# A change to a kernel

A Trainium2 kernel in raw Bass. Each change is traced through the code before it is run; then its result is given, and at the end why.

## The inputs

From the reference program:

~~~python
kernel_name = 'mk_seq_preln_d1_jaxref_r8_008e20'
~~~

The reference program's inputs, by name, type and shape:

~~~text
L0_attn_x: float32 [32, 256, 128]
L0_attn_W_in: float32 [512, 128]
L0_attn_conv_w: float32 [256, 1, 4]
L0_attn_conv_b: float32 [256]
L0_attn_W_gate: float32 [96, 256]
L0_attn_W_delta: float32 [256, 64]
L0_attn_delta_bias: float32 [256]
L0_attn_A_log: float32 [256, 16]
L0_attn_D: float32 [256]
L0_attn_W_out: float32 [128, 256]
L0_ffn_gate_w: float32 [8, 128]
L0_ffn_w_gate: float32 [8, 128, 176]
L0_ffn_w_up: float32 [8, 128, 176]
L0_ffn_w_down: float32 [8, 176, 128]
L0_ffn_sw_gate: float32 [128, 352]
L0_ffn_sw_up: float32 [128, 352]
L0_ffn_sw_down: float32 [352, 128]
~~~

## The kernel

This version passes the check below. Parts that the changes do not touch are left out, as marked.

~~~python
from contextlib import ExitStack
import concourse.bass as bass
from concourse import mybir
ALU = mybir.AluOpType
ACT = mybir.ActivationFunctionType
AX = mybir.AxisListType
F32 = mybir.dt.float32
F32R = mybir.dt.float32r
P = 128
SEQS, T, DIM = 32, 256, 128
HIDDEN, STATES, RANK, TAPS = 256, 16, 64, 4
HALVES = HIDDEN // P
TILES = T // P
GS = 4
CB = P // GS
JB = P // CB
SG = STATES // GS
GROUPS = HALVES * SG
GATES = RANK + 2 * STATES
EXPERTS, WIDTH, SHARED = 8, 176, 352
ROUTED = EXPERTS * WIDTH
FEATURES = ROUTED + SHARED
RCHUNKS = ROUTED // P
CHUNKS = -(-FEATURES // P)
# ... lines 25 to 27 left out
COMBS = -(-RCHUNKS // 2)
PARTS = 2
PRODUCTS = ((0, 0), (1, 0), (0, 1))
EPS = 1e-5
# ... lines 32 to 39 stand in the diff
    return list(range(2 * i, min(2 * i + 2, RCHUNKS)))
def build(nc, x, W_in, conv_w, conv_b, W_gate, W_delta, delta_bias, A_log, Dskip, W_out,
          gate_w, w_gate, w_up, w_down, sw_gate, sw_up, sw_down, out):
    with ExitStack() as ctx:
        def sb(name, shape, dt=F32):
            return ctx.enter_context(nc.sbuf_tensor(name, shape, dt))
        def sem(name):
            return ctx.enter_context(nc.semaphore(name))
# ... lines 48 to 61 left out
        gate_staged = state[:].rearrange("p b j t -> p (b j t)")[:, 0:FEATURES]
        up_staged = read[:].rearrange("p b j t -> p (b j t)")[:, 0:FEATURES]
        taps = sb("taps", [P, HALVES, TAPS])
        conv_bias = sb("conv_bias", [P, HALVES])
        delta_b = sb("delta_b", [P, HALVES])
# ... lines 67 to 74 left out
        wout = sb("wout", [P, HALVES, DIM])
        router = sb("router", [DIM, EXPERTS])
        ffn_gate = [sb(f"ffn_gate{i}", [DIM, FEATURES], F32R) for i in range(PARTS)]
# ... lines 78 to 83 stand in the diff
        x_in = [sb(f"x_in{i}", [P, TILES, DIM]) for i in range(RX)]
        stats1 = sb("stats1", [P, TILES, 6])
        stats2 = sb("stats2", [P, TILES, 6])
        mean_var = sb("mean_var", [P, 2 * TILES, 2])
# ... lines 88 to 91 left out
        xn = sb("xn", [P, TILES, DIM])
        xnT_parts = [sb(f"xnT_part{i}", [DIM, TAPS - 1 + T], F32R) for i in range(PARTS)]
        u = [sb(f"u{i}", [P, HALVES, T]) for i in range(2)]
# ... lines 95 to 100 stand in the diff
        inject = sb("inject", [P, RI, JB, T])
        y_gated = sb("y_gated", [P, HALVES, T])
        x1 = [sb(f"x1_{i}", [P, TILES, DIM]) for i in range(2)]
        xn2 = sb("xn2", [P, TILES, DIM])
        xn2T_parts = [[sb(f"xn2T{b}_part{i}", [DIM, T], F32R) for i in range(PARTS)] for b in range(2)]
        logit = sb("logit", [P, TILES, EXPERTS])
        ahead = sb("ahead", [P, TILES * EXPERTS, 2, EXPERTS])
        top = sb("top", [P, TILES])
        shifted = sb("shifted", [P, TILES, EXPERTS])
# ... lines 110 to 116 left out
        result = [sb(f"result{i}", [P, TILES, DIM]) for i in range(2)]
        decay_ps = ctx.enter_context(nc.psum_tensor("decay_ps", [P, 2, JB, T], F32))
        banks = [ctx.enter_context(nc.psum_tensor(f"work{i}_ps", [P, 512], F32)) for i in range(3)]
# ... lines 120 to 139 stand in the diff
        consts = sem("consts")
        ffn_loaded = sem("ffn_loaded")
        ffn_high = sem("ffn_high")
        ffn_ready = sem("ffn_ready")
        prep = sem("prep")
        prep_a = sem("prep_a")
        turned = sem("turned")
        weights_ready = sem("weights_ready")
        decay_zero = sem("decay_zero")
        x_loaded = [sem(f"x_loaded{i}") for i in range(RX)]
        stats_done = sem("stats_done")
        ln1_var = sem("ln1_var")
        ln2_var = sem("ln2_var")
        ln_small = sem("ln_small")
# ... lines 154 to 156 left out
        ln2_done = sem("ln2_done")
        xnT_mm = sem("xnT_mm")
        xnT_high = sem("xnT_high")
        xnT_low = sem("xnT_low")
# ... lines 161 to 163 left out
        gate_done = sem("gate_done")
        g_mm = sem("g_mm")
        g_done = sem("g_done")
# ... lines 167 to 169 left out
        z_mm = sem("z_mm")
# ... lines 171 to 180 stand in the diff
        decay_done = sem("decay_done")
# ... lines 182 to 185 left out
        y_taken = sem("y_taken")
        proj_mm = sem("proj_mm")
        x1_done = sem("x1_done")
        xn2T_mm = sem("xn2T_mm")
        xn2T_high = sem("xn2T_high")
        xn2T_low = sem("xn2T_low")
        logit_mm = sem("logit_mm")
        rank_steps = sem("rank_steps")
        tied_done = sem("tied_done")
        rank_done = sem("rank_done")
        shifted_done = sem("shifted_done")
# ... lines 197 to 203 left out
        h_done = sem("h_done")
        cb_mm = sem("cb_mm")
        hc_done = sem("hc_done")
        down_mm = sem("down_mm")
        result_done = sem("result_done")
# ... lines 209 to 235 left out
        def count(value):
            return max(value, 0)
        def steps(body):
            for k in range(-2, SEQS + 3):
                body(k, lambda lag, k=k: 0 <= k + lag < SEQS)
# ... lines 241 to 247 stand in the diff
        def _(sp):
# ... lines 249 to 341 left out
        def _(act):
# ... lines 343 to 355 left out
            def body(k, on):
                f = k - 2
                def silu(m):
                    r, at = rows(ORDER[m]), CHUNKS * f + m
                    act.wait_ge(gu_mm, at + 1)
                    act.wait_ge(h_done, count(at - 2))
                    act.activation(g_silu[m % 3][0:r, :], banks[BANK[m]][0:r, 0:T], ACT.Silu).then_inc(silu_done, 1)
                def decays(n, q):
                    half, g = divmod(q, SG)
                    at = GROUPS * n + q
                    act.wait_ge(rep_in[half], 16 * JB * (n + 1))
                    act.wait_ge(state_done, count(at - 1))
                    for j in range(JB):
                        col = (g * HALVES + half) * JB + j
                        last = act.activation(decay_ps[:, at % 2, j, 1:T], rep[n % 2][:, half * JB + j, 0, 1:T], ACT.Exp,
                                              scale=neg_a[:, col:col + 1])
                    last.then_inc(decay_done, 1)
                if on(1) or on(-2):
                    act.preload_act_table_set("silu_and_others")
                if on(1):
                    n = k + 1
                    act.wait_ge(conv_mm, n + 1)
                    act.wait_ge(sum_done, count(GROUPS * (n - 2) + SG + 1))
                    for half in range(HALVES):
                        last = act.activation(u[n % 2][:, half, :], conv_ps[:, half * T:(half + 1) * T], ACT.Silu,
                                              bias=conv_bias[:, half:half + 1])
# ... lines 382 to 387 stand in the diff
                    act.wait_ge(bc_out, 16 * n)
# ... lines 389 to 398 stand in the diff
                    act.copy(ffn_up[0][:], up_staged).then_inc(ffn_high, 1)
                if on(1) or on(0) or on(-2):
                    act.preload_act_table_set("exp_and_others")
                if on(-2):
                    act.wait_ge(shifted_done, f + 1)
                    act.activation(expd[:], shifted[:], ACT.Exp).then_inc(expd_done, 1)
                if on(0):
                    decays(k, 2)
# ... lines 407 to 433 stand in the diff
                    if on(-1):
# ... lines 435 to 457 stand in the diff
                    act.wait_ge(gate_mm, n + 1)
                    act.wait_ge(y_taken, count(HALVES * (n - 1)))
                    act.activation(gate[n % 2][:].rearrange("p c t -> p (c t)"), gate_ps[:],
# ... lines 461 to 471 stand in the diff
                    act.wait_ge(xnT_mm, n)
                    for j in range(TILES):
                        last = act.activation(xn[:, j, :], x_in[n % RX][:, j, :], ACT.Identity, scale=rstd[:, j:j + 1],
                                              bias=shift[:, j:j + 1])
                    last.then_inc(ln1_done, 1)
                if on(-1):
                    n = k - 1
                    act.wait_ge(ln_shift, k + 3)
                    act.wait_ge(xn2T_mm, n)
                    for j in range(TILES):
                        last = act.activation(xn2[:, j, :], x1[n % 2][:, j, :], ACT.Identity,
# ... lines 483 to 490 stand in the diff
                    act.wait_ge(gate_mm, n)
                    act.copy(xnT_parts[0][:, TAPS - 1:], xnT_ps).then_inc(xnT_high, 1)
                if on(-1):
                    n = k - 1
                    act.wait_ge(xn2T_mm, n + 1)
# ... lines 496 to 502 left out
        def _(dve):
            for part in xnT_parts:
                dve.memset(part[:, 0:TAPS - 1].bitcast(F32), 0.0).then_inc(prep, 1)
# ... lines 506 to 511 stand in the diff
                    dve.tensor_scalar(wconv_rows[:, half, tap, :], win_rows[:, half, :],
# ... lines 513 to 518 stand in the diff
                                turned_ps[:, half, :]).then_inc(weights_ready, 1)
            dve.wait_ge(prep_a, 1)
            dve.tensor_copy(router[:], banks[0][:, 0:EXPERTS]).then_inc(weights_ready, 1)
            dve.tensor_copy(conv_bias[:], turned_vectors[:, 0:HALVES]).then_inc(weights_ready, 1)
            dve.tensor_copy(delta_b[:], turned_vectors[:, HALVES:2 * HALVES]).then_inc(weights_ready, 1)
# ... lines 524 to 537 left out
            def body(k, on):
                f = k - 2
                def scan(q):
                    at = GROUPS * k + q
                    dve.wait_ge(decay_done, at + 1)
                    dve.wait_ge(inject_done, at + 1)
                    dve.wait_ge(read_done, count(at - RS + 1))
                    dve.tensor_tensor_scan(state[:, at % RS].rearrange("p j t -> p (j t)"),
                                           decay_ps[:, at % 2].rearrange("p j t -> p (j t)"),
                                           inject[:, at % RI].rearrange("p j t -> p (j t)"), 0.0,
                                           ALU.mult, ALU.add).then_inc(state_done, 1)
                def gated_up(m):
                    r, at = rows(ORDER[m]), CHUNKS * f + m
                    dve.wait_ge(silu_done, at + 1)
                    dve.wait_ge(down_mm, count(at - CHUNKS + 1))
                    dve.tensor_tensor(features[0:r, ORDER[m], :], g_silu[m % 3][0:r, :], banks[BANK[m]][0:r, T:2 * T],
                                      ALU.mult).then_inc(h_done, 1)
                def weigh(i):
                    chunks = comb_chunks(i)
                    to = features[:, chunks[0]:chunks[-1] + 1, :].rearrange("p c t -> p (c t)")
                    dve.wait_ge(cb_mm, COMBS * f + i + 1)
                    dve.wait_ge(h_done, CHUNKS * f + NSH + chunks[-1] + 1)
                    dve.tensor_tensor(to, to, banks[COMB_BANK[i]][:, 0:len(chunks) * T], ALU.mult).then_inc(hc_done, 1)
                def take_y(n, half):
                    dve.wait_ge(sum_done, GROUPS * n + SG * (half + 1))
# ... lines 563 to 650 stand in the diff
                                      ALU.add).then_inc(rank_done, 1)
                    dve.wait_ge(expd_done, f + 1)
                    dve.tensor_reduce(total[:], expd[:], AX.X, ALU.add).then_inc(comb_steps, 1)
                    dve.wait_ge(rank_done, f + 1)
                    dve.scalar_tensor_tensor(out=picked[:].rearrange("p j e -> p (j e)"), in0=rank_ps, scalar=1.5,
                                             in1=expd[:].rearrange("p j e -> p (j e)"), op0=ALU.is_lt,
# ... lines 657 to 665 stand in the diff
                    dve.scalar_tensor_tensor(out=comb_ps, in0=picked[:], scalar=SCALE,
                                             in1=inv_ps.unsqueeze(2).broadcast_to([P, TILES, EXPERTS]), op0=ALU.mult,
                                             op1=ALU.mult).then_inc(comb_steps, 1)
                    dve.wait_ge(comb_steps, 6 * f + 6)
                    dve.wait_ge(combT_mm, f)
                    dve.tensor_copy(comb_parts[:, :, 0:EXPERTS], comb_ps).then_inc(comb_split, 1)
                    dve.wait_ge(comb_split, 2 * f + 1)
# ... lines 673 to 724 stand in the diff
                    pe.transpose(turned_ps[:, half, tap * P:(tap + 1) * P], wconv_rows[:, half, tap, :], ident[:])
                pe.transpose(turned_ps[:, 2, cols], win_rows[:, HALVES + half, :], ident[:])
                pe.transpose(turned_ps[:, 2, (2 + half) * P:(3 + half) * P], wout_rows[:, cols], ident[:])
                pe.transpose(turned_ps[:, 3, half * P:half * P + GATES], wgate_rows[:, cols],
# ... lines 729 to 735 left out
            def body(k, on):
                f = k - 2
                def sum_states(n, q):
                    half, g = divmod(q, SG)
                    at = GROUPS * n + q
                    if g == 0:
                        pe.matmul(y_ps, skip[:, half, :], u[n % 2][:, half, :], start=True, stop=False,
                                  skip_group_check=True)
                    pe.wait_ge(read_done, at + 1)
                    for j in range(JB):
                        last = pe.matmul(y_ps[j * CB:(j + 1) * CB, :], sum_sel[:], read[:, at % RR, j, :],
                                         start=False, stop=(g == SG - 1), skip_group_check=True)
                    last.then_inc(sum_done, 1)
                def gate_up(m, n):
                    chunk, r, bank = ORDER[m], rows(ORDER[m]), banks[BANK[m]]
                    for side, weights in enumerate((ffn_gate, ffn_up)):
                        for w, d in PRODUCTS:
                            last = pe.matmul(bank[0:r, side * T:(side + 1) * T],
                                             weights[w][:, chunk * P:chunk * P + r], xn2T_parts[n % 2][d][:],
                                             start=(w + d == 0), stop=(d == 1))
                    last.then_inc(gu_mm, 1)
                def taken(m):
                    return CHUNKS * f + m + 1
                def spread_comb(i):
                    pe.wait_ge(combT_done, f + 1)
                    for at, chunk in enumerate(comb_chunks(i)):
                        last = pe.matmul(banks[COMB_BANK[i]][:, at * T:(at + 1) * T], csel[:, chunk * P:(chunk + 1) * P],
                                         combT[:], start=True, stop=True)
                    last.then_inc(cb_mm, 1)
                def down(m):
# ... lines 766 to 771 left out
                    for j in range(TILES):
                        last = pe.matmul(down_ps[:, j * DIM:(j + 1) * DIM], features[0:r, chunk, j * P:(j + 1) * P],
# ... lines 774 to 776 left out
                if on(1):
                    n = k + 1
                    pe.wait_ge(u_done, n + 1)
                    for half in range(HALVES):
# ... lines 781 to 824 stand in the diff
                    pe.wait_ge(comb_split, 2 * f + 2)
# ... lines 826 to 836 stand in the diff
                    if on(1):
                        pe.wait_ge(dd_done, k + 2)
# ... lines 839 to 855 stand in the diff
                                             xnT_parts[d][:, TAPS - 1:], start=(w + d == 0), stop=(d == 1))
                    last.then_inc(gate_mm, 1)
                if on(0):
# ... lines 859 to 867 stand in the diff
                        pe.wait_ge(result_done, f)
# ... lines 869 to 948 stand in the diff
        'L0_ffn_w_up', 'L0_ffn_w_down', 'L0_ffn_sw_gate', 'L0_ffn_sw_up', 'L0_ffn_sw_down']
# ... lines 950 to 964 left out
~~~

## The check

Each version is built for the chip and then run in the instruction-level simulator with its race detector on. The run must end, and the outputs must be finite and agree with the reference within bounds. A version can fail by a data race, a semaphore race, a deadlock, NaN or inf, wrong values, a read of memory that it has not written, or a refusal by the build. The simulator fills memory that was never written with NaN and refuses most reads of bytes that still belong to an earlier tile.

## Change 1, to the kernel above

~~~diff
--- before.py
+++ after.py
@@ -32,8 +32,9 @@
 SCALE = 2.5
 LOW = 32
 RX, RI, RS, RR = 5, 4, 3, 3
-BANK = [2, 0, 2, 1, 0, 0, 1, 2, 0, 1, 2, 0, 1, 2]
-COMB_BANK = [0, 2, 0, 2, 0, 2]
+BANK = [0, 2, 1, 0, 2, 1, 0, 2, 0, 2, 1, 0, 2, 1]
+EARLY = 8
+COMB_BANK = [2, 0, 2, 0, 2, 0]
 def rows(chunk):
     return P if chunk < CHUNKS - 1 else LAST
 def comb_chunks(i):
@@ -78,6 +79,8 @@
         ffn_up = [sb(f"ffn_up{i}", [DIM, FEATURES], F32R) for i in range(PARTS)]
         ffn_down = sb("ffn_down", [P, CHUNKS, DIM])
         ident = sb("ident", [P, P])
+        neg_ident = sb("neg_ident", [P, P])
+        neg_one = sb("neg_one", [P, 1])
         sum_sel = sb("sum_sel", [P, CB])
         before = sb("before", [P, EXPERTS, EXPERTS])
         csel = sb("csel", [LOW + EXPERTS, ROUTED], F32R)
@@ -95,6 +98,8 @@
         gate = [sb(f"gate{i}", [P, HALVES, T]) for i in range(2)]
         g_sb = sb("g_sb", [GATES, T])
         z_e = sb("z_e", [P, HALVES, T])
+        z_w = sb("z_w", [P, HALVES, T])
+        z_kept = sb("z_kept", [P, HALVES, T])
         z_relu = sb("z_relu", [P, HALVES, T])
         dd = sb("dd", [P, HALVES, 2, T])
         bc = [sb(f"bc{i}", [P, 2, SG, T]) for i in range(2)]
@@ -120,20 +125,21 @@
         acc_ps = ctx.enter_context(nc.psum_tensor("acc_ps", [P, 512], F32))
         y_ps = acc_ps[:, 0:T]
         down_ps = acc_ps[:, T:2 * T]
-        conv_ps = banks[0]
-        g_ps = banks[0][0:GATES, 0:T]
-        xn2T_ps = banks[0][:, 0:T]
-        gate_ps = banks[1]
-        combT_ps = banks[1][0:LOW + EXPERTS, 0:T]
-        proj_ps = banks[2][:, 0:TILES * DIM]
-        z_ps = banks[2][:].rearrange("p (c t) -> p c t", c=HALVES)
-        xnT_ps = banks[2][:, 0:T]
-        logit_ps = banks[1][:, 0:16].rearrange("p (j e) -> p j e", j=TILES)
-        rank_ps = banks[1][:, 16:32]
-        picked_sum_ps = banks[1][:, 32:34]
-        inv_ps = banks[1][:, 34:36]
-        comb_ps = banks[1][:, 48:64].rearrange("p (j e) -> p j e", j=TILES)
-        equal_ps = banks[1][:, 128:256]
+        z_ps = banks[0][:].rearrange("p (c t) -> p c t", c=HALVES)
+        gate_ps = banks[0]
+        conv_ps = banks[1]
+        g_ps = banks[1][0:GATES, 0:T]
+        proj_ps = banks[1][:, 0:TILES * DIM]
+        delta_ps = banks[1][:].rearrange("p (c t) -> p c t", c=HALVES)
+        xnT_ps = banks[1][:, 0:T]
+        xn2T_ps = banks[1][:, 0:T]
+        combT_ps = banks[2][0:LOW + EXPERTS, 0:T]
+        logit_ps = banks[2][:, 0:16].rearrange("p (j e) -> p j e", j=TILES)
+        rank_ps = banks[2][:, 16:32]
+        picked_sum_ps = banks[2][:, 32:34]
+        inv_ps = banks[2][:, 34:36]
+        comb_ps = banks[2][:, 48:64].rearrange("p (j e) -> p j e", j=TILES)
+        equal_ps = banks[2][:, 128:256]
         bc_dram = nc.dram_tensor("bc_rows", (GS, 2, SG, T), F32).ap()
         w_loaded = sem("w_loaded")
         ident_steps = sem("ident_steps")
@@ -171,10 +177,10 @@
         z_abs_done = sem("z_abs_done")
         z_exp_done = sem("z_exp_done")
         z_one_done = sem("z_one_done")
-        z_lost_done = sem("z_lost_done")
+        z_relu_done = sem("z_relu_done")
+        z_kept_done = sem("z_kept_done")
         z_log_done = sem("z_log_done")
-        z_sum_done = sem("z_sum_done")
-        delta_done = sem("delta_done")
+        delta_mm = sem("delta_mm")
         du_done = sem("du_done")
         dd_done = sem("dd_done")
         rep_in = [sem(f"rep_in{i}") for i in range(HALVES)]
@@ -241,7 +247,7 @@
         turned_ps = decay_ps[:].rearrange("p w (g h) t -> p (w g) (h t)", h=2)
         turned_vectors = banks[0][:, 16:16 + 3 * HALVES]
         turned_a = banks[0][:, 32:32 + HALVES * JB * SG]
-        HIGH_STEPS = 4 * HALVES + 6 + HALVES
+        HIGH_STEPS = 4 * HALVES + 7 + HALVES
         WEIGHT_STEPS = HIGH_STEPS + 3 * HALVES
         block = ctx.enter_context(nc.Block())
         @block.sync
@@ -382,6 +388,7 @@
                     last.then_inc(u_done, 1)
                 if on(-2):
                     silu(0)
+                    silu(1)
                 if on(1):
                     n = k + 1
                     act.wait_ge(g_mm, n + 1)
@@ -389,10 +396,8 @@
                     act.wait_ge(z_mm, n)
                     act.copy(g_sb[:], g_ps).then_inc(g_done, 1)
                 if on(-2):
-                    silu(1)
-                    silu(2)
-                    silu(3)
-                    silu(4)
+                    for m in range(2, EARLY):
+                        silu(m)
                 if on(1) and not on(0):
                     act.wait_ge(ffn_loaded, 16 * len(ffn_loads))
                     act.copy(ffn_gate[0][:], gate_staged).then_inc(ffn_high, 1)
@@ -407,27 +412,33 @@
                 if on(1):
                     n = k + 1
                     act.wait_ge(z_mm, n + 1)
-                    act.wait_ge(delta_done, n)
+                    act.wait_ge(delta_mm, n)
                     for half in range(HALVES):
                         last = act.activation(z_e[:, half, :], z_ps[:, half, :], ACT.Abs, bias=delta_b[:, half:half + 1])
                     last.then_inc(z_abs_done, 1)
                     for half in range(HALVES):
-                        act.activation(z_relu[:, half, :], z_ps[:, half, :], ACT.Relu, bias=delta_b[:, half:half + 1])
+                        last = act.activation(z_relu[:, half, :], z_ps[:, half, :], ACT.Relu,
+                                              bias=delta_b[:, half:half + 1])
+                    last.then_inc(z_relu_done, 1)
                     act.wait_ge(z_abs_done, n + 1)
                     act.activation(z_e[:], z_e[:], ACT.Exp, scale=-1.0).then_inc(z_exp_done, 1)
                     act.wait_ge(z_exp_done, n + 1)
-                    act.activation(z_ps, z_e[:], ACT.Identity, bias=1.0).then_inc(z_one_done, 1)
-                if on(0):
-                    decays(k, 3)
+                    act.activation(z_w[:], z_e[:], ACT.Identity, bias=1.0).then_inc(z_one_done, 1)
+                    act.wait_ge(z_one_done, n + 1)
+                    act.activation(z_kept[:], z_w[:], ACT.Identity, bias=neg_one[:, 0:1]).then_inc(z_kept_done, 1)
                 if on(-2):
                     act.wait_ge(combT_mm, f + 1)
                     act.wait_ge(cb_mm, COMBS * f)
                     act.copy(combT[:], combT_ps).then_inc(combT_done, 1)
                 if on(0):
+                    decays(k, 3)
                     decays(k, 4)
-                    decays(k, 5)
+                if on(2) or on(-1) or on(1):
+                    act.preload_act_table_set("natural_log")
+                if on(1):
+                    n = k + 1
+                    act.activation(z_w[:], z_w[:], ACT.Ln).then_inc(z_log_done, 1)
                 if on(2) or on(-1):
-                    act.preload_act_table_set("natural_log")
                     act.wait_ge(ln_shift, k + 2)
                     if on(2):
                         act.wait_ge(ln1_var, TILES * (k + 3))
@@ -435,23 +446,19 @@
                         act.wait_ge(ln2_var, TILES * k)
                     act.activation(log_var[:], mean_var[:, :, 1], ACT.Ln, bias=eps[:, 0:1]).then_inc(ln_small, 1)
                     act.activation(neg_mean[:], mean_var[:, :, 0], ACT.Copy, scale=-1.0).then_inc(ln_small, 1)
-                if on(1):
-                    n = k + 1
-                    act.wait_ge(z_lost_done, n + 1)
-                    act.activation(z_ps, z_ps, ACT.Ln).then_inc(z_log_done, 1)
                 if on(1) or on(-2):
                     act.preload_act_table_set("silu_and_others")
                 if on(-2):
-                    silu(5)
-                    silu(6)
+                    silu(EARLY)
+                    silu(EARLY + 1)
                 if on(1):
                     n = k + 1
                     act.wait_ge(du_done, n + 1)
                     for half in range(HALVES):
                         act.wait_ge(rep_in[half], 16 * JB * n)
-                    act.copy(dd[:, :, 0, :], z_ps).then_inc(dd_done, 1)
-                if on(-2):
-                    for m in range(7, CHUNKS):
+                    act.copy(dd[:, :, 0, :], delta_ps).then_inc(dd_done, 1)
+                if on(-2):
+                    for m in range(EARLY + 2, CHUNKS):
                         silu(m)
                 if on(1):
                     n = k + 1
@@ -461,11 +468,14 @@
                                    ACT.Silu).then_inc(gate_done, 1)
                 if on(2) or on(-1):
                     act.preload_act_table_set("exp_and_others")
+                if on(0):
+                    decays(k, 5)
+                    decays(k, 6)
                 if on(2) or on(-1):
                     act.wait_ge(ln_small, 2 * (k + 3))
                     act.activation(rstd[:], log_var[:], ACT.Exp, scale=-0.5).then_inc(ln_rstd, 1)
                 if on(0):
-                    decays(k, 6)
+                    decays(k, 7)
                 if on(2):
                     n = k + 2
                     act.wait_ge(ln_shift, k + 3)
@@ -483,8 +493,6 @@
                                               scale=rstd[:, TILES + j:TILES + j + 1],
                                               bias=shift[:, TILES + j:TILES + j + 1])
                     last.then_inc(ln2_done, 1)
-                if on(0):
-                    decays(k, 7)
                 if on(2):
                     n = k + 2
                     act.wait_ge(xnT_mm, n + 1)
@@ -506,6 +514,7 @@
             dve.memset(comb_parts[:].bitcast(F32), 0.0).then_inc(prep, 1)
             dve.memset(mean_var[:], 1.0).then_inc(prep, 1)
             dve.memset(eps[:], EPS).then_inc(prep, 1)
+            dve.memset(neg_one[:], -1.0).then_inc(prep, 1)
             dve.wait_ge(w_loaded, 16 * len(setup_loads))
             for half in range(HALVES):
                 for tap in range(TAPS):
@@ -513,6 +522,7 @@
                                       taps[:, half, tap:tap + 1], None, ALU.mult).then_inc(prep, 1)
             dve.wait_ge(consts, 5)
             dve.tensor_copy(csel[:], csel_rows).then_inc(weights_ready, 1)
+            dve.tensor_scalar(neg_ident[:], ident[:], -1.0, None, ALU.mult).then_inc(weights_ready, 1)
             dve.wait_ge(turned, 1)
             for half in range(HALVES):
                 dve.tensor_copy(wconv[0][:, half, :, :].rearrange("d k h -> d (k h)"),
@@ -563,88 +573,44 @@
                     dve.wait_ge(proj_mm, n)
                     dve.wait_ge(gate_done, n + 1)
                     dve.tensor_tensor(y_gated[:, half, :], y_ps, gate[n % 2][:, half, :], ALU.mult).then_inc(y_taken, 1)
+                def chunks(*ms):
+                    if on(-2):
+                        for m in ms:
+                            gated_up(m)
                 if on(0):
                     scan(0)
-                if on(-2):
-                    dve.wait_ge(logit_mm, f + 1)
-                    dve.tensor_copy(logit[:], logit_ps).then_inc(rank_steps, 1)
-                    dve.tensor_reduce(top[:], logit_ps, AX.X, ALU.max).then_inc(rank_steps, 1)
-                    gated_up(0)
-                    dve.wait_ge(rank_steps, 4 * f + 2)
-                    dve.tensor_tensor(shifted[:], logit_ps, top[:].unsqueeze(2).broadcast_to([P, TILES, EXPERTS]),
-                                      ALU.subtract).then_inc(shifted_done, 1)
-                    theirs = logit[:].unsqueeze(2).broadcast_to([P, TILES, EXPERTS, EXPERTS])
-                    mine = logit_ps.unsqueeze(3).broadcast_to([P, TILES, EXPERTS, EXPERTS])
-                    dve.tensor_tensor(equal_ps.rearrange("p (j e o) -> p j e o", j=TILES, e=EXPERTS), theirs, mine,
-                                      ALU.is_equal).then_inc(rank_steps, 1)
-                    dve.tensor_tensor(ahead[:, :, 0, :].rearrange("p (j e) o -> p j e o", j=TILES), theirs, mine,
-                                      ALU.is_gt).then_inc(rank_steps, 1)
+                chunks(0, 1)
                 if on(-1):
                     take_y(k - 1, 1)
-                if on(-2):
-                    dve.wait_ge(rank_steps, 4 * f + 4)
-                    dve.tensor_tensor(ahead[:, :, 1, :].rearrange("p (j e) o -> p j e o", j=TILES),
-                                      equal_ps.rearrange("p (j e o) -> p j e o", j=TILES, e=EXPERTS),
-                                      before[:].unsqueeze(1).broadcast_to([P, TILES, EXPERTS, EXPERTS]),
-                                      ALU.mult).then_inc(tied_done, 1)
+                chunks(2)
                 if on(-3):
                     n = k - 3
                     dve.wait_ge(down_mm, CHUNKS * (n + 1))
                     dve.wait_ge(stored[n % 2], 16 * (n // 2))
                     dve.tensor_tensor(result[n % 2][:].rearrange("p j d -> p (j d)"), down_ps,
                                       x1[n % 2][:].rearrange("p j d -> p (j d)"), ALU.add).then_inc(result_done, 1)
+                chunks(3, 4)
+                if on(0):
+                    scan(1)
+                chunks(5)
                 if on(2):
                     n = k + 2
                     dve.wait_ge(x_loaded[n % RX], 16 * (n // RX + 1))
                     for j in range(TILES):
                         last = dve.bn_stats(stats1[:, j, :], x_in[n % RX][:, j, :])
                     last.then_inc(stats_done, 1)
-                if on(-2):
-                    gated_up(1)
+                chunks(6, 7)
                 if on(2):
                     n = k + 2
                     dve.wait_ge(stats_done, n + 1 + count(k - 1))
                     dve.wait_ge(ln_small, 2 * (k + 2))
                     for j in range(TILES):
                         dve.bn_aggr(mean_var[:, j, :], stats1[:, j, :]).then_inc(ln1_var, 1)
-                if on(-2):
-                    gated_up(2)
-                if on(0):
-                    scan(1)
-                if on(-2):
-                    gated_up(3)
                 if on(-1):
                     n = k - 1
                     dve.wait_ge(proj_mm, n + 1)
                     dve.tensor_tensor(x1[n % 2][:].rearrange("p j d -> p (j d)"), proj_ps,
                                       x_in[n % RX][:].rearrange("p j d -> p (j d)"), ALU.add).then_inc(x1_done, 1)
-                if on(-2):
-                    gated_up(4)
-                if on(-1):
-                    n = k - 1
-                    dve.wait_ge(x1_done, n + 1)
-                    for j in range(TILES):
-                        last = dve.bn_stats(stats2[:, j, :], x1[n % 2][:, j, :])
-                    last.then_inc(stats_done, 1)
-                    dve.wait_ge(stats_done, min(k + 3, SEQS) + n + 1)
-                    dve.wait_ge(ln_small, 2 * (k + 2))
-                    for j in range(TILES):
-                        dve.bn_aggr(mean_var[:, TILES + j, :], stats2[:, j, :]).then_inc(ln2_var, 1)
-                if on(1) and not on(0):
-                    dve.wait_ge(ffn_high, PARTS)
-                    dve.tensor_tensor(ffn_gate[1][:], gate_staged, ffn_gate[0][:].bitcast(F32),
-                                      ALU.subtract).then_inc(ffn_ready, 1)
-                    dve.tensor_tensor(ffn_up[1][:], up_staged, ffn_up[0][:].bitcast(F32),
-                                      ALU.subtract).then_inc(ffn_ready, 1)
-                if on(0):
-                    scan(2)
-                if on(1):
-                    n = k + 1
-                    dve.wait_ge(z_one_done, n + 1)
-                    dve.scalar_tensor_tensor(out=z_e[:], in0=z_ps, scalar=1.0, in1=z_e[:], op0=ALU.subtract,
-                                             op1=ALU.subtract).then_inc(z_lost_done, 1)
-                if on(0):
-                    scan(3)
                 if on(-2):
                     dve.wait_ge(tied_done, f + 1)
                     dve.tensor_reduce(rank_ps, ahead[:].rearrange("p r w o -> p r (w o)"), AX.X,
@@ -657,9 +623,29 @@
                                              op1=ALU.mult).then_inc(comb_steps, 1)
                     dve.wait_ge(comb_steps, 6 * f + 2)
                     dve.tensor_reduce(picked_sum_ps, picked[:], AX.X, ALU.add).then_inc(comb_steps, 1)
+                if on(-1):
+                    n = k - 1
+                    dve.wait_ge(x1_done, n + 1)
+                    for j in range(TILES):
+                        last = dve.bn_stats(stats2[:, j, :], x1[n % 2][:, j, :])
+                    last.then_inc(stats_done, 1)
+                if on(-2):
                     dve.wait_ge(comb_steps, 6 * f + 3)
                     dve.scalar_tensor_tensor(out=denom[:], in0=total[:], scalar=1e-20, in1=picked_sum_ps, op0=ALU.mult,
                                              op1=ALU.add).then_inc(comb_steps, 1)
+                if on(-1):
+                    n = k - 1
+                    dve.wait_ge(stats_done, min(k + 3, SEQS) + n + 1)
+                    dve.wait_ge(ln_small, 2 * (k + 2))
+                    for j in range(TILES):
+                        dve.bn_aggr(mean_var[:, TILES + j, :], stats2[:, j, :]).then_inc(ln2_var, 1)
+                if on(1) and not on(0):
+                    dve.wait_ge(ffn_high, PARTS)
+                    dve.tensor_tensor(ffn_gate[1][:], gate_staged, ffn_gate[0][:].bitcast(F32),
+                                      ALU.subtract).then_inc(ffn_ready, 1)
+                    dve.tensor_tensor(ffn_up[1][:], up_staged, ffn_up[0][:].bitcast(F32),
+                                      ALU.subtract).then_inc(ffn_ready, 1)
+                if on(-2):
                     dve.wait_ge(comb_steps, 6 * f + 4)
                     dve.reciprocal(inv_ps, denom[:]).then_inc(comb_steps, 1)
                     dve.wait_ge(comb_steps, 6 * f + 5)
@@ -673,52 +659,67 @@
                     dve.tensor_tensor(comb_parts[:, :, LOW:], comb_ps, comb_parts[:, :, 0:EXPERTS].bitcast(F32),
                                       ALU.subtract).then_inc(comb_split, 1)
                 if on(0):
-                    scan(4)
-                if on(1):
-                    n = k + 1
-                    dve.wait_ge(z_log_done, n + 1)
-                    dve.wait_ge(z_lost_done, n + 1)
-                    dve.tensor_tensor(z_ps, z_ps, z_e[:], ALU.subtract).then_inc(z_sum_done, 1)
-                    dve.wait_ge(z_sum_done, n + 1)
-                    dve.tensor_tensor(z_ps, z_ps, z_relu[:], ALU.add).then_inc(delta_done, 1)
-                    dve.wait_ge(delta_done, n + 1)
+                    scan(2)
+                    scan(3)
+                if on(1):
+                    n = k + 1
+                    dve.wait_ge(delta_mm, n + 1)
                     for half in range(HALVES):
                         dve.wait_ge(rep_in[half], 16 * JB * n)
-                    dve.tensor_tensor(dd[:, :, 1, :], z_ps, u[n % 2][:], ALU.mult).then_inc(du_done, 1)
-                if on(0):
+                    dve.tensor_tensor(dd[:, :, 1, :], delta_ps, u[n % 2][:], ALU.mult).then_inc(du_done, 1)
+                chunks(8, 9, 10)
+                if on(0):
+                    scan(4)
                     take_y(k, 0)
-                if on(-2):
-                    gated_up(5)
-                    gated_up(6)
-                    gated_up(7)
+                chunks(11, 12, 13)
                 if on(0):
                     scan(5)
                 if on(-2):
-                    for m in range(8, CHUNKS):
-                        gated_up(m)
+                    for i in range(4):
+                        weigh(i)
                 if on(0):
                     scan(6)
-                if on(-2):
-                    for i in range(COMBS):
-                        weigh(i)
-                if on(0):
-                    scan(7)
                 if on(2):
                     n = k + 2
                     dve.wait_ge(xnT_high, n + 1)
                     dve.tensor_tensor(xnT_parts[1][:, TAPS - 1:], xnT_ps, xnT_parts[0][:, TAPS - 1:].bitcast(F32),
                                       ALU.subtract).then_inc(xnT_low, 1)
+                if on(-2):
+                    weigh(4)
                 if on(-1):
                     n = k - 1
                     dve.wait_ge(xn2T_high, n + 1)
                     dve.tensor_tensor(xn2T_parts[n % 2][1][:], xn2T_ps, xn2T_parts[n % 2][0][:].bitcast(F32),
                                       ALU.subtract).then_inc(xn2T_low, 1)
+                if on(-2):
+                    weigh(5)
+                if on(0):
+                    scan(7)
+                if on(-1):
+                    n = k - 1
+                    dve.wait_ge(logit_mm, n + 1)
+                    dve.tensor_copy(logit[:], logit_ps).then_inc(rank_steps, 1)
+                    dve.tensor_reduce(top[:], logit_ps, AX.X, ALU.max).then_inc(rank_steps, 1)
+                    dve.wait_ge(rank_steps, 4 * n + 2)
+                    dve.tensor_tensor(shifted[:], logit_ps, top[:].unsqueeze(2).broadcast_to([P, TILES, EXPERTS]),
+                                      ALU.subtract).then_inc(shifted_done, 1)
+                    theirs = logit[:].unsqueeze(2).broadcast_to([P, TILES, EXPERTS, EXPERTS])
+                    mine = logit_ps.unsqueeze(3).broadcast_to([P, TILES, EXPERTS, EXPERTS])
+                    dve.tensor_tensor(equal_ps.rearrange("p (j e o) -> p j e o", j=TILES, e=EXPERTS), theirs, mine,
+                                      ALU.is_equal).then_inc(rank_steps, 1)
+                    dve.tensor_tensor(ahead[:, :, 0, :].rearrange("p (j e) o -> p j e o", j=TILES), theirs, mine,
+                                      ALU.is_gt).then_inc(rank_steps, 1)
+                    dve.wait_ge(rank_steps, 4 * n + 4)
+                    dve.tensor_tensor(ahead[:, :, 1, :].rearrange("p (j e) o -> p j e o", j=TILES),
+                                      equal_ps.rearrange("p (j e o) -> p j e o", j=TILES, e=EXPERTS),
+                                      before[:].unsqueeze(1).broadcast_to([P, TILES, EXPERTS, EXPERTS]),
+                                      ALU.mult).then_inc(tied_done, 1)
             steps(body)
         @block.tensor
         def _(pe):
             pe.wait_ge(w_loaded, 16 * len(setup_loads))
             pe.wait_ge(consts, 5)
-            pe.wait_ge(prep, PARTS + 3 + HALVES * TAPS)
+            pe.wait_ge(prep, PARTS + 4 + HALVES * TAPS)
             for half in range(HALVES):
                 cols = slice(half * P, (half + 1) * P)
                 for tap in range(TAPS):
@@ -781,44 +782,45 @@
                         last = pe.matmul(g_ps, wg[:, half, :], u[n % 2][:, half, :], start=(half == 0),
                                          stop=(half == HALVES - 1))
                     last.then_inc(g_mm, 1)
+                if on(-1):
+                    sum_states(k - 1, GROUPS - 1)
                 if on(-2):
                     if on(1):
                         pe.wait_ge(g_done, k + 2)
-                    gate_up(1, f)
-                if on(-1):
-                    sum_states(k - 1, GROUPS - 1)
-                if on(-2):
-                    pe.wait_ge(h_done, taken(0))
                     gate_up(2, f)
-                    pe.wait_ge(tied_done, f + 1)
-                    gate_up(3, f)
-                    pe.wait_ge(h_done, taken(1))
-                    gate_up(4, f)
+                    for m, freed in ((3, 0), (4, 1), (5, 2)):
+                        pe.wait_ge(h_done, taken(freed))
+                        gate_up(m, f)
+                if on(0):
+                    pe.wait_ge(y_taken, HALVES * k)
+                    pe.wait_ge(result_done, count(k - 2))
+                    sum_states(k, 0)
+                if on(-2):
+                    for m, freed in ((6, 3), (7, 4)):
+                        pe.wait_ge(h_done, taken(freed))
+                        gate_up(m, f)
                 if on(-1):
                     n = k - 1
                     if on(-2):
-                        pe.wait_ge(h_done, taken(2))
+                        pe.wait_ge(h_done, taken(5))
+                    elif on(1):
+                        pe.wait_ge(g_done, k + 2)
                     pe.wait_ge(y_taken, HALVES * (n + 1))
                     for j in range(TILES):
                         for half in range(HALVES):
                             last = pe.matmul(proj_ps[:, j * DIM:(j + 1) * DIM], y_gated[:, half, j * P:(j + 1) * P],
                                              wout[:, half, :], start=(half == 0), stop=(half == HALVES - 1))
                     last.then_inc(proj_mm, 1)
-                if on(0):
-                    pe.wait_ge(y_taken, HALVES * k)
-                    pe.wait_ge(result_done, count(k - 2))
-                    sum_states(k, 0)
                 if on(1):
                     n = k + 1
                     pe.wait_ge(g_done, n + 1)
-                    if on(-1):
-                        pe.wait_ge(x1_done, k)
+                    if on(-2):
+                        pe.wait_ge(h_done, taken(6))
+                    else:
+                        pe.wait_ge(gate_done, n)
                     for half in range(HALVES):
                         last = pe.matmul(z_ps[:, half, :], wdelta[:, half, :], g_sb[0:RANK, :], start=True, stop=True)
                     last.then_inc(z_mm, 1)
-                if on(-2):
-                    pe.wait_ge(h_done, taken(4))
-                    gate_up(5, f)
                 if on(0):
                     sum_states(k, 1)
                 if on(-2):
@@ -826,11 +828,32 @@
                     for j in range(TILES):
                         last = pe.transpose(combT_ps[:, j * P:(j + 1) * P], comb_parts[:, j, :].bitcast(F32), ident[:])
                     last.then_inc(combT_mm, 1)
+                    if on(1):
+                        pe.wait_ge(z_relu_done, k + 2)
+                    else:
+                        pe.wait_ge(h_done, taken(6))
+                    gate_up(8, f)
+                if on(1):
+                    n = k + 1
+                    if on(-1):
+                        pe.wait_ge(x1_done, k)
+                    delta_all = delta_ps.rearrange("p c t -> p (c t)")
+                    pe.wait_ge(z_exp_done, n + 1)
+                    pe.matmul(delta_all, ident[:], z_e[:].rearrange("p c t -> p (c t)"), start=True, stop=False)
+                    pe.wait_ge(z_kept_done, n + 1)
+                    pe.matmul(delta_all, neg_ident[:], z_kept[:].rearrange("p c t -> p (c t)"), start=False, stop=False)
+                    pe.wait_ge(z_relu_done, n + 1)
+                    pe.matmul(delta_all, ident[:], z_relu[:].rearrange("p c t -> p (c t)"), start=False, stop=False)
                 if on(0):
                     sum_states(k, 2)
                 if on(-2):
                     pe.wait_ge(combT_done, f + 1)
-                    gate_up(6, f)
+                    gate_up(9, f)
+                if on(1):
+                    n = k + 1
+                    pe.wait_ge(z_log_done, n + 1)
+                    pe.matmul(delta_all, ident[:], z_w[:].rearrange("p c t -> p (c t)"), start=False,
+                              stop=True).then_inc(delta_mm, 1)
                 if on(0):
                     sum_states(k, 3)
                 if on(-2):
@@ -839,17 +862,17 @@
                     elif on(-1):
                         pe.wait_ge(x1_done, k)
                     else:
-                        pe.wait_ge(h_done, taken(2))
-                    gate_up(7, f)
-                    for m, freed in ((8, 5), (9, 6), (10, 7), (11, 8), (12, 9), (13, 10)):
+                        pe.wait_ge(h_done, taken(5))
+                    gate_up(10, f)
+                    for m, freed in ((11, 8), (12, 9), (13, 10)):
                         pe.wait_ge(h_done, taken(freed))
                         gate_up(m, f)
                 if on(1):
                     n = k + 1
                     if on(-2):
-                        pe.wait_ge(h_done, taken(12))
+                        pe.wait_ge(h_done, taken(11))
                     else:
-                        pe.wait_ge(gate_done, n)
+                        pe.wait_ge(z_relu_done, n + 1)
                     for half in range(HALVES):
                         for w, d in PRODUCTS:
                             last = pe.matmul(gate_ps[:, half * T:(half + 1) * T], wo[w][:, half, :],
@@ -859,9 +882,12 @@
                     pe.wait_ge(y_taken, HALVES * k + 1)
                     sum_states(k, 4)
                 if on(-2):
-                    pe.wait_ge(h_done, taken(11))
+                    pe.wait_ge(h_done, taken(12))
                     spread_comb(0)
-                    pe.wait_ge(h_done, taken(13))
+                    if on(1):
+                        pe.wait_ge(gate_done, k + 2)
+                    else:
+                        pe.wait_ge(h_done, taken(11))
                     spread_comb(1)
                     if not on(0):
                         pe.wait_ge(y_taken, HALVES * SEQS)
@@ -869,80 +895,80 @@
                     down(0)
                     down(1)
                     down(2)
+                    for i in (2, 3):
+                        pe.wait_ge(hc_done, COMBS * f + i - 1)
+                        spread_comb(i)
+                        down(2 * i - 1)
+                        down(2 * i)
                 if on(0):
                     sum_states(k, 5)
-                if on(-2):
-                    pe.wait_ge(hc_done, COMBS * f + 1)
-                    spread_comb(2)
-                    pe.wait_ge(hc_done, COMBS * f + 2)
-                    spread_comb(3)
-                    for m in range(3, 7):
-                        down(m)
-                    pe.wait_ge(hc_done, COMBS * f + 3)
-                    spread_comb(4)
-                    pe.wait_ge(hc_done, COMBS * f + 4)
-                    spread_comb(5)
-                    down(7)
-                    down(8)
                 if on(2):
                     n = k + 2
                     if on(-2):
-                        pe.wait_ge(hc_done, COMBS * (f + 1))
+                        pe.wait_ge(h_done, taken(13))
                     elif on(1):
                         pe.wait_ge(dd_done, k + 2)
                     pe.wait_ge(ln1_done, n + 1)
                     for j in range(TILES):
                         last = pe.transpose(xnT_ps[:, j * P:(j + 1) * P], xn[:, j, :], ident[:])
                     last.then_inc(xnT_mm, 1)
-                if on(-1):
-                    n = k - 1
+                if on(-2):
+                    pe.wait_ge(hc_done, COMBS * f + 3)
+                    spread_comb(4)
+                    down(7)
+                    down(8)
+                if on(-1):
+                    n = k - 1
+                    if on(2):
+                        pe.wait_ge(xnT_low, k + 3)
+                    elif on(-2):
+                        pe.wait_ge(h_done, taken(13))
+                    pe.wait_ge(ln2_done, n + 1)
+                    for j in range(TILES):
+                        last = pe.transpose(xn2T_ps[:, j * P:(j + 1) * P], xn2[:, j, :], ident[:])
+                    last.then_inc(xn2T_mm, 1)
+                if on(-2):
+                    pe.wait_ge(hc_done, COMBS * f + 4)
+                    spread_comb(5)
+                    down(9)
+                    down(10)
+                if on(0):
+                    sum_states(k, 6)
+                if on(-1):
+                    n = k - 1
+                    pe.wait_ge(xn2T_low, n + 1)
                     if on(-2):
                         pe.wait_ge(hc_done, COMBS * f + 5)
-                    elif on(1):
-                        pe.wait_ge(g_done, k + 2)
-                    pe.wait_ge(ln2_done, n + 1)
-                    for j in range(TILES):
-                        last = pe.transpose(xn2T_ps[:, j * P:(j + 1) * P], xn2[:, j, :], ident[:])
-                    last.then_inc(xn2T_mm, 1)
-                if on(0):
-                    sum_states(k, 6)
-                if on(-2):
-                    for m in range(9, CHUNKS):
-                        down(m)
+                    for j in range(TILES):
+                        for d in range(PARTS):
+                            last = pe.matmul(logit_ps[:, j, :], xn2T_parts[n % 2][d][:, j * P:(j + 1) * P].bitcast(F32),
+                                             router[:], start=(d == 0), stop=(d == PARTS - 1))
+                    last.then_inc(logit_mm, 1)
                 if on(2):
                     n = k + 2
-                    if on(-1):
-                        pe.wait_ge(xn2T_low, k)
-                    elif on(1):
-                        pe.wait_ge(g_done, k + 2)
-                    pe.wait_ge(xnT_high, n + 1)
+                    pe.wait_ge(xnT_low, n + 1)
                     for half in range(HALVES):
                         for w, d in PRODUCTS:
-                            if d == 1:
-                                pe.wait_ge(xnT_low, n + 1)
                             for tap in range(TAPS):
                                 last = pe.matmul(conv_ps[:, half * T:(half + 1) * T], wconv[w][:, half, tap, :],
                                                  xnT_parts[d][:, tap:tap + T], start=(w + d + tap == 0),
                                                  stop=(d == 1 and tap == TAPS - 1))
                     last.then_inc(conv_mm, 1)
-                if on(-1):
-                    n = k - 1
-                    pe.wait_ge(xn2T_low, n + 1)
-                    if on(1):
-                        pe.wait_ge(gate_done, k + 2)
-                    elif on(-2):
-                        pe.wait_ge(h_done, taken(12))
-                    for j in range(TILES):
-                        for d in range(PARTS):
-                            last = pe.matmul(logit_ps[:, j, :], xn2T_parts[n % 2][d][:, j * P:(j + 1) * P].bitcast(F32),
-                                             router[:], start=(d == 0), stop=(d == PARTS - 1))
-                    last.then_inc(logit_mm, 1)
+                if on(-2):
+                    for m in (11, 12, 13):
+                        down(m)
+                if on(-1):
+                    n = k - 1
                     if k == 1:
                         pe.wait_ge(ffn_ready, PARTS)
                         pe.wait_ge(ffn_loaded, 16 * len(ffn_loads))
-                    if not on(2) and on(-2):
+                    if on(-2):
                         pe.wait_ge(hc_done, COMBS * (f + 1))
+                    else:
+                        pe.wait_ge(gate_done, k + 2)
                     gate_up(0, n)
+                    pe.wait_ge(tied_done, n + 1)
+                    gate_up(1, n)
             steps(body)
 _INS = ['L0_attn_x', 'L0_attn_W_in', 'L0_attn_conv_w', 'L0_attn_conv_b', 'L0_attn_W_gate', 'L0_attn_W_delta',
         'L0_attn_delta_bias', 'L0_attn_A_log', 'L0_attn_D', 'L0_attn_W_out', 'L0_ffn_gate_w', 'L0_ffn_w_gate',
~~~

### Trace

1. Hunks, in order.
 - BANK and COMB_BANK are remapped over `banks[0..2]`; EARLY=8.
 - New SBUF: neg_ident (512 B), neg_one (4 B), z_w and z_kept (2048 B each).
 - PSUM views: z and gate go to bank 0. conv, g, proj, delta, xnT and xn2T go to bank 1. combT, logit and rank go to bank 2.
 - Semaphores: z_relu_done, z_kept_done and delta_mm replace z_lost_done, z_sum_done and delta_done. HIGH_STEPS rises by 1.
 - ACT: silu, z, Ln and decays(3..7) are reordered.
 - DVE: neg_one memset (prep) and neg_ident (weights_ready). The body is reordered, with ranking moved to the end for n=k-1.
 - PE: prep wait +1, delta as four matmuls, all bank waits renewed, gate_up(1) moved to the previous trip's end.

2. Setup counts. prep: 2 (xnT parts) + comb_parts + mean_var + eps + neg_one = 6, plus HALVES*TAPS = 8, gives 14. PE waits `PARTS + 4 + HALVES * TAPS` = 14. neg_ident adds one weights_ready, and HIGH_STEPS goes from 16 to 17. `dve.wait_ge(consts, 5)` precedes the read of ident, the same wait PE makes before transposing with it. ACT reads neg_one only after z_mm, which PE issues after its prep wait, so that write is ordered. Any use of HIGH_STEPS at 524 to 537 is left out. Growth is 4612 B per partition; the total cannot be formed.

3. Is the delta arithmetic the same? Before: Ln(w) - ((w-1) - e) + relu. Now: `ident`·z_e, `neg_ident`·z_kept with z_kept = w-1, `ident`·z_relu, `ident`·z_w after Ln. The sum is e - (w-1) + relu + ln w, which is identical. Each matmul is 512 fp32 columns, exactly one bank. Only the first has start=True. Between the third and fourth, PE issues sum_states(k,2) in acc_ps and gate_up(9), where BANK[9]=2. Neither touches bank 1, so the has_written bits survive.

4. z buffers. ACT waits `delta_mm, n` before rewriting z_e, z_relu, z_w and z_kept, so PE has finished the old ones. z_one_done precedes the read of z_w. In-place Ln overwrites z_w after z_kept has read it. Both run on ScalarE, with no wait on z_kept_done between them, and Ln reads a z_w covered by the same wait. PE reads z_w only after z_log_done. Likely closed.

5. Bank 0: m = 0,3,6, z, 8, 11, gate, comb 1,3,5.
 - m=3 waits taken(0) and m=6 waits taken(3).
 - z waits taken(6), else gate_done n.
 - m=8 waits z_relu_done or taken(6), and m=11 waits taken(8).
 - gate waits taken(11), else z_relu_done.
 - spread 1 waits gate_done k+2 or taken(11), spread 3 waits hc 2, spread 5 waits hc 4.
 - gate_up(0,n) waits hc 6, or gate_done k+2 at k=1.
 Every link is present.

6. Bank 2: m = 1,4,7, rank scratch, combT, 9, 12, comb 0,2,4, logit.
 - m=4 waits taken(1) and m=7 waits taken(4).
 - DVE writes rank_ps after its own chunk 7. combT waits comb_split 2f+2, m=9 waits combT_done, m=12 waits taken(9).
 - spread 0 waits taken(12), spread 2 waits hc 1, spread 4 waits hc 3. logit waits hc 5, and weigh(4) is the fifth.
 - gate_up(1) waits tied_done n+1, the last reader of equal_ps.
 Is anything in bank 2 needed across gate_up(1,4,7)? rank_ps is computed afterwards from `ahead` in SBUF, and expd from `shifted`. Closed.

7. Bank 1: g, m=2, m=5, proj, delta, m=10, 13, xnT, xn2T, conv.
 - m=2 waits g_done k+2 and m=5 waits taken(2).
 - proj waits taken(5), or g_done at k=1. delta waits x1_done k, with g_done already met before z.
 - m=10 waits dd_done, x1_done or taken(5), and m=13 waits taken(10).
 - xnT waits taken(13) or dd_done. xn2T waits xnT_low k+3, or taken(13) for k≥30.
 - conv comes after xnT_low, and after xn2T_low through the logit step. g waits u_done, the reader of conv.
 Could ACT and DVE both read delta_ps? dd copy waits `du_done, n + 1`, so no collision.

8. acc_ps. Result k-3 is read after take_y(k-1,1), which needs sum_done 8k, and sum_states(k,0) waits result_done k-2. take_y(k,0) precedes sum(k,4) through y_taken 2k+1. down(0) comes later, with `not on(0)` covered by y_taken 64. The y start for half 1 precedes down(0), and the next start follows down(13). Clean.

9. Deadlock on a middle trip, k=5 (f=3). PE: g(6), sum(4,7), gate_up 2..5, sum(5,0), gate_up 6,7. ACT: u, silu 0,1, g copy, silu 2..7. DVE: scan 0, chunks 0,1, take_y, 2, result, 3,4, scan 1, 5,6,7. silu 3 needs chunk 0; silu 7 needs chunk 4; all come earlier. proj needs chunk 5; x1 follows. Comb work needs expd, which ACT makes before z. z needs chunk 6. comb_split is reached before scan 2.

10. Middle part. ACT decays(4) needs state_done for scan 2, whose DVE predecessors are the comb steps, independent of it. Ln follows; PE's fourth matmul follows sum(5,2), needing scan 2. du follows scan 3, with decay 3 already issued. dd follows silu 8,9, which need chunks 6 and 7. PE sum(5,3) needs scan 3, and gate_up 10 needs dd. Scan 4 uses decay 4, and take_y(5,0) uses sum(5,3). Chunks 11 to 13 lead to gate, then decays 5,6,7 need scans 3,4,5. No cycle.

11. Tail. DVE: scan 5, weigh 0..3, scan 6, xnT_low, weigh 4, xn2T_low, weigh 5, scan 7, ranking. PE: spread 0..3, sum 5, xnT, spread 4, xn2T (xnT_low), spread 5, sum 6, logit (hc 5), conv, down 11..13. weigh 4 needs spread 4, which stands before xn2T on PE. xn2T_low needs the transposes, not spread 5. down(7),(8) use chunks 4,5, weighed by hc 3. Down's own waits are partly left out, but each weighted pair stands behind a matching hc wait except 11..13, whose weighing nothing later on PE holds up. Closed.

12. Edges.
 - k=-2: xnT into unused bank 1.
 - k=-1: z waits gate_done 0; delta waits only the z semaphores.
 - k=1: gate_up(0,0) follows ffn_ready and gate_done 3. rank_steps waits are 4n+2=2 and 4n+4=4 with n=0.
 - k=2: the comb block waits tied_done 1, already met.
 - k=33: m=8 waits taken(6), m=10 waits taken(5), spread 1 waits taken(11).
 - stats_done order is unchanged: stats1, aggr1, stats2, aggr2.

13. Reuse and tables. `shifted` for n=k-1 is written after DVE waited `expd_done, f + 1`. x1[n%2] is rewritten after result k-3 and behind DVE's proj_mm wait, whose matmuls PE issues after its own result_done or taken(5) wait. decays 3,4 stand before natural_log and 5..7 after the exp preload, which on(2) or on(-1) issues for every k from 0 to 31. z_kept runs in the same set as the z_w Identity. Ln now has its preload for on(1) too.

14. No fault found. The riskiest access is the split delta accumulation in bank 1, closed by x1_done before its start and dd_done before gate_up(10). Remaining doubt rests on the left-out queues and on total SBUF space. The forecast is a pass.

Verdict before the run: it passes the check (chance of passing: 85 in 100).

### Result

The version passed the check. It also gave the right result on a Trainium2 chip.

## Why change 1 passed

A near version failed with a data race:

~~~text
PsumBankConflict: PSUM bank conflict (core 0): PE WRITE(work1_ps) and the earlier DVE READ(work1_ps) both use PSUM bank 5, partitions 0-31, and nothing orders them: the earlier instruction is DVE instruction #35 and engine PE is only synchronized with DVE instructions through #34.
Prior Instruction I-7785 : DVE TensorTensor wait:S[xnT_high]>=1 out=[dt.float32r@xnT_part1_set+3:[[259, 128], [1, 256]]] in=[dt.float32@work1_ps_set:[[512, 128], [1, 256]], dt.float32@xnT_part0_set+3:[[259, 128], [1, 256]]] op=AluOpType.subtract  update:S[xnT_low]++1
[cut]
~~~

From that version to this one:

~~~diff
--- before.py
+++ after.py
@@ -947,9 +947,7 @@
                 if on(2):
                     n = k + 2
-                    pe.wait_ge(xnT_high, n + 1)
+                    pe.wait_ge(xnT_low, n + 1)
                     for half in range(HALVES):
                         for w, d in PRODUCTS:
-                            if d == 1:
-                                pe.wait_ge(xnT_low, n + 1)
                             for tap in range(TAPS):
                                 last = pe.matmul(conv_ps[:, half * T:(half + 1) * T], wconv[w][:, half, tap, :],
~~~

The pass could most easily have broken at the conv matmuls. The change puts `conv_ps = banks[1]` on the same bank as `xnT_ps = banks[1][:, 0:T]`. VectorE reads `xnT_ps` for the subtract that increments `xnT_low`, so the first conv write must wait for that read. `pe.wait_ge(xnT_low, n + 1)` now stands before all conv matmuls.

The near version waited only on `xnT_high` there. It took `xnT_low` inside `if d == 1`, after the d = 0 products had already written the bank. Its message names a PE write of `work1_ps` against the VectorE TensorTensor that waits `S[xnT_high]>=1` and updates `S[xnT_low]`. PE was synchronized only through DVE #34, and the read is #35.

In the kernel before the change the late wait was enough. `conv_ps` was `banks[0]` and `xnT_ps` lay in `banks[2]`, so for the conv matmuls `xnT_low` protected only the operand `xnT_parts[1]`.

The deciding rule comes from the message and the Trainium skill's PSUM page: two engines' accesses to one bank and quadrant must be ordered. The VectorE read of the other view, `xn2T_ps`, is covered by the `xn2T_low` wait before the logit matmuls.

The trace in hindsight. The forecast was right. Step 7 decided it: "conv comes after xnT_low", although step 14 ranks the delta accumulation as riskier.

Step 10 misstates the direct wait: "silu 8,9, which need chunks 6 and 7". `count(at - 2)` asks for h_done counts 14f+6 and 14f+7, so chunks 5 and 6; the conclusion stands.

Step 11 is false for middle trips: "except 11..13". The logit wait for hc 5 precedes down 11 and 12 there, leaving only 13.

Step 8's "Clean" rests on unprinted flags of the down matmuls in `acc_ps`, where y is still accumulating. Step 11's chunk map rests on the unprinted `ORDER`. The build settles the SBUF space, and the simulator pass settles the left-out queues and waits for the simulator; the chip run gave the right result.

To carry over. When PSUM views are moved so that a matmul's output shares a bank with an earlier view, check that the wait for that view's last reader stands before the first matmul, not only before the one that uses the reader's result.
